# A change to a kernel

A Trainium2 kernel in raw Bass. Each change is traced through the code before it is run; then its result is given, and at the end why.

## The inputs

From the reference program:

~~~python
kernel_name = 'mk_vit_tower_d1_tok_img768_r4_e8acd8'
~~~

The reference program's inputs, by name, type and shape:

~~~text
x: float32 [64, 3, 224, 224]
L0_tok_freq_weight_h: float32 [16]
L0_tok_freq_weight_w: float32 [9]
L0_tok_proj_w: float32 [192, 432]
L0_tok_proj_b: float32 [192]
L0_tok_cls_token: float32 [1, 1, 192]
L0_tok_position_embeddings: float32 [1, 197, 192]
L0_attn_A_re: float32 [192, 64]
L0_attn_A_im: float32 [192, 64]
L0_attn_B_mat: float32 [192, 64]
L0_attn_C_mat: float32 [192, 64]
L0_attn_delta: float32 [192]
L0_ffn_router_w: float32 [192, 8]
L0_ffn_w_gate: float32 [8, 192, 192]
L0_ffn_w_up: float32 [8, 192, 192]
L0_ffn_w_down: float32 [8, 192, 192]
L0_ffn_ws_gate: float32 [192, 768]
L0_ffn_ws_up: float32 [192, 768]
L0_ffn_ws_down: float32 [768, 192]
L0_ffn_sg_w: float32 [192, 1]
L0_ffn_sg_b: float32 [1]
~~~

## The kernel

This version passes the check below. Parts that the changes do not touch are left out, as marked.

~~~python
from contextlib import ExitStack
import numpy as np
import concourse.bass as bass
from concourse import mybir
F32 = mybir.dt.float32
F16 = mybir.dt.float16
U32 = mybir.dt.uint32
ALU = mybir.AluOpType
ACT = mybir.ActivationFunctionType
B, C, IMG, P = 64, 3, 224, 16
SIDE = IMG // P
NPATCH = SIDE * SIDE
HALF = NPATCH // 2
SEQ = NPATCH + 1
D = 192
# ... lines 16 to 19 left out
NST = 64
E, HE, HS = 8, 192, 768
# ... lines 22 to 34 left out
CG = 8
NCG = D // CG
TC = NPATCH
DQ = DH // 2
SKIP = KL - SEQ
RW = SKIP + 1 + HALF + TC
AREA = max(12 * GT, NPATCH * DQ)
NEARLY = AREA // (CG * TC)
NTOK = B * SEQ
BT, NT = 512, 4
LAST_NT = 3
NBLK = NTOK // BT + 1
# ... lines 47 to 50 left out
XW = 2 * D
RX = XW + 8
W_SHARED = 4 * HS + NSH * D
W_EXPERT = 4 * HE + 2 * D
W_COLS = W_SHARED + E * W_EXPERT
UNIT = BT
# ... lines 57 to 59 left out
XROWS = FILL + NFILL * UNIT
OUT_ROWS = NTOK + UNIT
NTILE = (NBLK - 1) * NT + LAST_NT
HELD = NPATCH * DQ // D
OWN = 8
# ... lines 65 to 73 stand in the diff
STRAIGHT = MIN_UNITS - 2
def pixel_fold():
    pairs, selfs = [], []
# ... lines 77 to 86 left out
def dft_constants():
    first, _, npairs, rest = pixel_fold()
# ... lines 89 to 139 left out
    at, step = n * CG * RW, (2 * RW, CG // 2)
# ... lines 141 to 144 left out
def embed(nc, io, u, area, taps, pairs, resid, mixed, consts, early_in, row_out, yc, spare, weights):
    with ExitStack() as ctx:
        def sb(name, shape, dt=F32):
            return ctx.enter_context(nc.sbuf_tensor(name, shape, dt))
        def sem(name):
            return ctx.enter_context(nc.semaphore(name))
# ... lines 151 to 177 left out
        parts = ((0, ready, slice(0, ready * CG // 2)), (ready, NCG, slice(128 - (NCG - ready) * CG // 2, 128)))
# ... lines 179 to 184 left out
        add = sb("add", [HALF, 2, D])
# ... lines 186 to 209 left out
        block = ctx.enter_context(nc.Block())
        @block.sync
        def _(sp):
# ... lines 213 to 272 left out
        def _(act):
# ... lines 274 to 362 left out
        def _(pool):
            def rstd(g):
                i = g % NH
                pool.wait_ge(s["ve_ready"], g + 1)
                if g >= NH:
                    pool.wait_ge(s["u_ready"], g - NH + 1)
                nc.gpsimd.tensor_tensor(rs[i][:], ve[i][:], mhalf[:], ALU.pow).then_inc(s["rs_ready"], 1)
                pool.wait_ge(s["rs_ready"], g + 1)
                nc.gpsimd.tensor_tensor(nb[i][:], nm[i][:], rs[i][:], ALU.mult).then_inc(s["nb_ready"], 1)
            nc.gpsimd.memset(zero[:], 0.0).then_inc(s["pool_ready"], 1)
            nc.gpsimd.memset(mhalf[:], -0.5).then_inc(s["pool_ready"], 1)
            pool.wait_ge(s["pool_ready"], 2)
            pool.wait_ge(s["cmv_ready"], 1)
            nc.gpsimd.tensor_scalar(cve[:], cmv[:, 1:2], EPS, None, ALU.add).then_inc(s["cve_ready"], 1)
            pool.wait_ge(s["cve_ready"], 1)
            nc.gpsimd.tensor_tensor(crs[:], cve[:], mhalf[0:3, 0], ALU.pow).then_inc(s["cve_ready"], 1)
            def pair(part):
                at = parts[part][2]
                pool.wait_ge(s["sp_in"], 16 * (5 + part))
                pool.wait_ge(s["es_ready"], NG // QG)
                nc.gpsimd.tensor_copy(paired[at].rearrange("p t w -> p w t"), raw[at]).then_inc(s["pool_ready"], 1)
            for g in range(NG):
                rstd(g)
                if g in (KG + NK - 2, NG - 2):
                    pool.wait_ge(s["nb_ready"], g + 1)
                    pair(int(g == NG - 2))
                    pool.wait_ge(s["pool_ready"], 3 + int(g == NG - 2))
        @block.tensor
        def _(pe):
# ... lines 392 to 401 left out
            def tap_products(g, m):
                half, n = divmod((g - KG) * GI + m, NCG // 2)
                part = slice(half * NST, (half + 1) * NST)
# ... lines 405 to 446 left out
        def _(dve):
            n = [0]
            def step(ins):
                n[0] += 1
                ins.then_inc(s["vector_done"], 1)
                dve.wait_ge(s["vector_done"], n[0])
# ... lines 453 to 549 left out
            def finish(g):
                i = g % NH
                if g >= NH and by_act(g) < GI:
                    dve.wait_ge(s[f"h_out{i}"], 32 * (g // NH))
                    dve.wait_ge(s["u_ready"], g - NH + 1)
                for m in range(GI - by_act(g)):
                    dve.wait_ge(s["tokens_ready"], GI * g + m + 1)
                    nc.vector.scalar_tensor_tensor(
                        out=h[i][:, m].rearrange("p k d -> p (k d)"), in0=ps[0:HALF, GI * (g % 2) + m, 0:2 * D],
                        scalar=1.0 / SCALE, in1=add[:].rearrange("p k d -> p (k d)"),
                        op0=ALU.mult, op1=ALU.add).then_inc(s["h_dve"], 1)
                for name, count in all_evictions(g):
                    if count:
                        dve.wait_ge(s[name], count)
                if g >= 1:
                    dve.wait_ge(s["mv_ready"], g)
                for n in range(2 * GI):
                    last = nc.vector.bn_stats(st[:, n], h[i][:, n // 2, n % 2])
                last.then_inc(s["stats_ready"], 1)
                dve.wait_ge(s["stats_ready"], g + 1)
                if g >= NH:
                    dve.wait_ge(s["nb_ready"], g - NH + 1)
                for n in range(2 * GI):
                    last = nc.vector.bn_aggr(mv[i][:, n], st[:, n])
                last.then_inc(s["mv_ready"], 1)
                dve.wait_ge(s["mv_ready"], g + 1)
                nc.vector.tensor_scalar(nm[i][:], mv[i][:, :, 0:1], -1.0, None, ALU.mult)
                nc.vector.tensor_scalar(ve[i][:], mv[i][:, :, 1:2], EPS, None, ALU.add).then_inc(s["ve_ready"], 1)
# ... lines 578 to 634 left out
def mix(nc, u, area, y_stored, pairs, mixed, early_in, row_out, spare, block_stored, io, weights):
    with ExitStack() as ctx:
        def sb(name, shape, dt=F32):
            return ctx.enter_context(nc.sbuf_tensor(name, shape, dt))
        def sem(name):
            return ctx.enter_context(nc.semaphore(name))
# ... lines 641 to 649 left out
        block = ctx.enter_context(nc.Block())
# ... lines 651 to 653 left out
        def _(sp):
            def load(n):
                if n < HG:
                    load_toeplitz(sp, pairs, early[n % NEARLY], n, early_in[n % NEARLY])
                else:
                    load_toeplitz(sp, pairs, t[n % NTAP], n, t_in[n % NTAP])
            for n in range(HG, HG + NTAP):
                load(n)
            for n in range(NEARLY, HG):
                sp.wait_ge(conv1, n - NEARLY + 1)
                load(n)
            for n in range(HG + NTAP, NCG):
                sp.wait_ge(conv1, n - NTAP + 1)
                load(n)
            for n in range(2):
                load_weights(sp, io, weights, n)
            sp.wait_ge(row_out, 16 * 4)
        @block.tensor
        def _(pe):
            for n in range(NCG):
                if n < HG:
                    tile = early[n % NEARLY]
                    pe.wait_ge(early_in[n % NEARLY], 32 * (n // NEARLY + 1))
                else:
                    tile = t[n % NTAP]
                    pe.wait_ge(t_in[n % NTAP], 32 * ((n - HG) // NTAP + 1))
                for bank, (done, used) in enumerate(((conv0, y0), (conv1, y1))):
                    if n >= 2:
                        pe.wait_ge(used, n - 1)
                    for c in range(2 * bank, 2 * bank + 2):
                        col = (c % 2) * TC
                        for q in range(2):
                            o = ps[q * B:(q + 1) * B, 2 * (n % 2) + bank, col:col + TC]
                            nc.tensor.matmul(o, u[0:HALF + 1, 0, :, channel(n, q, c)], tile[:, q, c // 2, ::-1, c % 2],
                                             start=True, stop=False)
                        for q in range(2):
                            o = ps[q * B:(q + 1) * B, 2 * (n % 2) + bank, col + HALF:col + TC]
                            last = nc.tensor.matmul(o, u[0:HALF, 1, :, channel(n, q, c)],
                                                    tile[0:HALF, q, c // 2, ::-1, c % 2][:, 0:HALF],
                                                    start=False, stop=True)
                    last.then_inc(done, 1)
# ... lines 695 to 700 left out
        def _(act):
            for n in range(NCG):
                if n == HG:
                    act.wait_ge(y0, HG)
                    act.wait_ge(y1, HG)
                    store_mixed(act, y[0], mixed, 0, block_stored, 0, FIRST_IMAGES)
                act.wait_ge(conv0, n + 1)
                nc.scalar.mul(out_view(n, 0), sums(n, 0), 1.0 / SCALE).then_inc(y0, 1)
            act.wait_ge(y0, NCG)
            act.wait_ge(y1, NCG)
            store_mixed(act, y[1], mixed, 1, block_stored, 0, BLOCK_IMAGES)
            store_mixed(act, y[1], mixed, 1, y_stored, BLOCK_IMAGES, FIRST_IMAGES)
        @block.vector
        def _(dve):
            for n in range(NCG):
                dve.wait_ge(conv1, n + 1)
                nc.vector.tensor_scalar(out_view(n, 1), sums(n, 1), 1.0 / SCALE, None, ALU.mult).then_inc(y1, 1)
# ... lines 718 to 720 left out
def load_weights(queue, io, weights, n):
    at, width = weight_pieces()[n]
    queue.dma_start(weights["stage"][n % 2][:, 0:width], io["w_all"][:, at:at + width]).then_inc(weights["in"][n % 2], 16)
def load_constants(nc, io, ctx):
    def sb(name, shape, dt=F32):
        return ctx.enter_context(nc.sbuf_tensor(name, shape, dt))
    k = {"w_r": sb("wrf", [128, 2, E + 1]),
# ... lines 728 to 733 left out
         "in": ctx.enter_context(nc.semaphore("const_in"))}
    return k
def feed_forward(nc, io, spare, area, block_stored, y_stored, weights, resid, mixed, routed, parts, out, consts):
    with ExitStack() as ctx:
        t = {"w": [ctx.enter_context(nc.sbuf_tensor(f"ffn_w_{n}", [128, W_COLS], F16)) for n in ("hi", "lo")],
             "ident": consts["ident"],
             "units": ctx.enter_context(nc.sbuf_tensor("units", [128, 2, NU], U32)),
             "expert": ctx.enter_context(nc.sbuf_tensor("expert", [128, NU], F32)),
             "pairs": ctx.enter_context(nc.sbuf_tensor("pairs", [128, 1], U32)),
             "xt": [ctx.enter_context(nc.sbuf_tensor(f"xt{i}", [128, 3, BT], F16)) for i in range(XR)],
# ... lines 744 to 752 stand in the diff
    w = t["w"]
    wa = [x[:, 0:2 * HS].rearrange("p (k h) -> p k h", k=2) for x in w]
    wb = [x[:, 2 * HS:4 * HS].rearrange("p (k h) -> p k h", k=2) for x in w]
    wd = [x[:, 4 * HS:W_SHARED].rearrange("p (m d) -> p m d", m=NSH) for x in w]
    return wa, wb, wd
def sums_of(t, b, nt):
    n = b * NT
# ... lines 760 to 771 stand in the diff
        wr = [sb(f"wr_{n}", [128, 2, E + 1], F16) for n in ("hi", "lo")]
        wrf, tri, ids, ctab = (consts[n] for n in ("w_r", "tri", "ids", "ctab"))
        ones = sb("ones", [128, 128], F16)
        fields, _ = table_fields()
        def const(name, shape="p n -> p n", **kw):
# ... lines 777 to 781 left out
        eps = sb("eps2", [128, NT, 1])
# ... lines 783 to 789 left out
        NR = 3
# ... lines 791 to 801 left out
        words = [x[:, :, XW // 2:RX // 2] for x in rows_w]
# ... lines 803 to 813 left out
        carry = sb("carry", [128, 1])
# ... lines 815 to 823 left out
        units = sb("units_of", [128, E])
# ... lines 825 to 830 left out
        rowf = sb("rowf", [128, NU])
        colf = sb("colf", [128, NU])
        pairs2 = sb("pairs2", [128, NU // 2])
        pairf = sb("pairf", [128, 1])
        sg = [sb(f"sg{i}", [128, BT]) for i in range(2)]
        hf = [sb(f"hf{i}", [128, BT]) for i in range(2)]
        hh = [sb(f"hh{i}", [128, BT], F16) for i in range(2)]
        hl = [sb(f"hl{i}", [128, BT], F16) for i in range(2)]
        psg = ctx.enter_context(nc.psum_tensor("psg", [128, 2, 512], F32))
        psu = ctx.enter_context(nc.psum_tensor("psu", [128, 2, 512], F32))
# ... lines 841 to 854 stand in the diff
        def schedule(body):
            at = 0
            for p, n in enumerate(PACE):
                body(p, at, n)
                at += n
            assert at == NSH * NOW
        def turn(p):
            return 2 if p and PACE[p - 1] == 4 else 1
# ... lines 863 to 870 stand in the diff
                    sp.dma_start(yin[q][:, 0:nt, c * DQ:(c + 1) * DQ],
                                 rows(mixed[c], b, nt)).then_inc(s[f"rows_in{q}"], 16)
            def stage_in(n):
                if n >= 2:
                    sp.wait_ge(s["stage_lo"], n - 1)
                load_weights(sp, io, weights, n)
            sp.wait_ge(block_stored, 64)
# ... lines 878 to 880 left out
            sp.wait_ge(y_stored, 32)
# ... lines 882 to 887 left out
            for b in range(NBLK - 2):
                sp.wait_ge(s["h2_ready"], b + 1)
                if (b + 3) * BT > FIRST_IMAGES * SEQ:
                    sp.wait_ge(s["spare_out"], 32)
                    sp.wait_ge(s["area_out"], 64)
# ... lines 893 to 899 left out
            sp.wait_ge(s["fill_ready"], 1)
            for n in range(NFILL):
                sp.dma_start(routed[FILL + n * UNIT:FILL + (n + 1) * UNIT].rearrange("(t p) d -> p t d", p=128),
                             fill).then_inc(s["fillers"], 16)
            sp.dma_start(out[NTOK:OUT_ROWS].rearrange("(t p) d -> p t d", p=128),
                         fill[:, :, 0:XW // 2].bitcast(F32)).then_inc(s["fillers"], 16)
            sp.wait_ge(s["base_ready"], 1)
            for e in range(E):
                at = nc.sync.value_load(base_u[0:1, e:e + 1], min_val=e * CAP, max_val=e * CAP + NTOK)
# ... lines 909 to 916 stand in the diff
                    if c == 2 and b:
                        pe.wait_ge(s["ranks_read"], b)
                    for t in range(nt):
                        o = px16[c // 2][:, (c % 2) * BT + t * 128:(c % 2) * BT + (t + 1) * 128]
                        last = nc.tensor.transpose(o, xs[b % NR][:, t, c * 128:(c + 1) * 128], ident[:])
# ... lines 922 to 933 left out
            def ranks(b):
                pe.wait_ge(s["oh_ready"], b + 1)
# ... lines 936 to 953 left out
            def down(c):
# ... lines 955 to 966 left out
                last.then_inc(s["down"], 1)
            pe.wait_ge(consts["in"], 96)
            pe.wait_ge(s["wr_ready"], 1)
# ... lines 970 to 972 left out
            pe.wait_ge(s["stage_lo"], 3)
            def body(p, at, n):
                for i in range(n):
# ... lines 976 to 979 left out
                    if c == 2:
                        pe.wait_ge(s["stage_lo"], 4)
                    if c >= 2:
                        down(c - 2)
                    if i == 2 and p + 1 < NBLK:
                        transposes(p + 1, tiles(p + 1))
                    if i == 3 and p + 1 < NBLK:
                        router(p + 1, tiles(p + 1))
# ... lines 988 to 995 stand in the diff
            nc.scalar.copy(wr[0][:], wrf[:]).then_inc(s["wrf_hi"], 1)
            def normal(b, nt):
# ... lines 998 to 1003 left out
            def x_high(b, nt):
                act.wait_ge(s["xn_ready"], b + 1)
                if b >= NR:
                    act.wait_ge(s["xt_ps"], 2 * (b - NR) + 2)
                    act.wait_ge(s[f"sent{b % NR}"], SENT * (b // NR))
                nc.scalar.copy(xs[b % NR][:, 0:nt, 0:D], xn[:, 0:nt]).then_inc(s["xhi_ready"], 1)
            def x_out(b, nt):
# ... lines 1011 to 1018 left out
                nc.scalar.copy(xt[b % XR][:, 2, 0:nt * 128], px16[1][:, 0:nt * 128]).then_inc(s["xt_a"], 1)
# ... lines 1020 to 1032 left out
            def stage_high(n):
                at, width = pieces[n]
                act.wait_ge(staged[n % 2], 16 * (n // 2 + 1))
                nc.scalar.mul(w[0][:, at:at + width], stage[n % 2][:, 0:width], SCALE).then_inc(s["stage_hi"], 1)
# ... lines 1037 to 1042 left out
            def body(p, at, n):
                r = p + 1
                for i in range(n):
# ... lines 1046 to 1049 left out
                    if i == 0 and r < NBLK:
                        normal(r, tiles(r))
                        x_high(r, tiles(r))
                    if i == 1:
                        tanh(p, tiles(p))
                    if i == 2 and r < NBLK:
                        x_out(r, tiles(r))
                    if i == 3 and staged_at(p):
# ... lines 1058 to 1065 stand in the diff
            nc.gpsimd.memset(oh[:], 0.0).then_inc(s["memsets"], 1)
            pool.wait_ge(s["memsets"], 4)
            def rstd(b, nt):
# ... lines 1069 to 1083 left out
            def send(b, t):
                q = b % NR
                if t == 0:
                    pool.wait_ge(s["slots_ready"], b + 1)
                    if b:
                        pool.wait_ge(s["carried"], b)
                    nc.gpsimd.tensor_tensor(carry[:], eps[:, 0], eps[:, 0], ALU.add).then_inc(s["carried"], 1)
                for k in range(2):
                    nc.gpsimd.indirect_dma_start(
                        out=routed[:, :], out_offset=bass.IndirectOffsetOnAxis(ap=slot[q][:, k, t:t + 1], axis=0),
                        in_=rows_w[q][:, t, :], in_offset=None, bounds_check=XROWS - 1,
                        oob_is_err=False).then_inc(s[f"sent{q}"], 16)
# ... lines 1096 to 1099 left out
            def body(p, at, n):
                a = p + 2
                if p == NBLK - 1:
                    pool.wait_ge(s["stage_lo"], len(pieces))
                    nc.gpsimd.memset(fill.bitcast(F32), 0.0).then_inc(s["fill_clear"], 1)
                send(p, 0)
                send(p, 1)
                if a < NBLK:
                    rstd(a, tiles(a))
                send(p, 2)
                if a < NBLK:
                    x_low(a, tiles(a))
# ... lines 1112 to 1122 stand in the diff
            nc.vector.tensor_tensor(wr[1][:], wrf[:], wr[0][:], ALU.subtract).then_inc(s["wr_ready"], 1)
            def add(b, q, nt):
                dve.wait_ge(s[f"rows_in{q}"], 40 * (b - q) + 80)
                if b * NT >= OWN:
                    early = b * NT < OWN + SPARE
                    dve.wait_ge(s["spare_out" if early else "area_out"], 32 if early else 64)
# ... lines 1129 to 1143 left out
            def step(ins, b, k):
                ins.then_inc(s["route"], 1)
                dve.wait_ge(s["route"], ROUTE * b + k)
# ... lines 1147 to 1167 left out
                    nc.vector.tensor_tensor(oh[:, 0:NT], hot[:, 0], hot[:, 1], ALU.add).then_inc(s["oh_ready"], 1)
                else:
                    nc.vector.tensor_tensor(both[:], hot[:, 0], hot[:, 1], ALU.add).then_inc(s["last_block"], 1)
                    dve.wait_ge(s["last_block"], 1)
                    mask = valid[:, 1].unsqueeze(2).to_broadcast([128, NT, E])
                    nc.vector.tensor_tensor(oh[:, 0:NT], both[:], mask, ALU.mult).then_inc(s["oh_ready"], 1)
# ... lines 1174 to 1204 left out
                    nc.vector.tensor_tensor(slotf[:, :, 0:nt], slotf[:, :, 0:nt], away, ALU.add).then_inc(s["last_block"], 1)
# ... lines 1206 to 1208 left out
                nc.vector.tensor_copy(slot[q][:, :, 0:nt], slotf[:, :, 0:nt]).then_inc(s["slots_ready"], 1)
            def unit_table():
                k = [1]
                def step(ins):
                    k[0] += 1
                    ins.then_inc(s["table"], 1)
                    dve.wait_ge(s["table"], k[0])
                X = mybir.AxisListType.X
                nc.vector.tensor_copy(base_u[:], base[:]).then_inc(s["base_ready"], 1)
# ... lines 1218 to 1232 left out
                step(nc.vector.tensor_reduce(rowf[:], gj[:], op=ALU.add, axis=X))
                step(nc.vector.tensor_scalar(t["expert"][:], t["expert"][:], 1.0, None, ALU.subtract))
                nc.vector.scalar_tensor_tensor(out=rowf[:], in0=const("unit"), scalar=float(UNIT), in1=rowf[:],
# ... lines 1236 to 1248 stand in the diff
                dve.wait_ge(s["u_ps"], c + 1)
                if c >= 2:
                    dve.wait_ge(s["hl_ready"], c - 1)
                nc.vector.scalar_tensor_tensor(out=hf[i][:], in0=psu[:, i], scalar=1.0 / SCALE, in1=sg[i][:],
                                               op0=ALU.mult, op1=ALU.mult).then_inc(s["hf_ready"], 1)
            def low(c):
                dve.wait_ge(s["hh_ready"], c + 1)
                nc.vector.tensor_tensor(hl[c % 2][:], hf[c % 2][:], hh[c % 2][:],
                                        ALU.subtract).then_inc(s["hl_ready"], 1)
            def token_out(b):
                dve.wait_ge(s["down"], NSH * (b + 1))
                for i in range(NT):
# ... lines 1261 to 1264 left out
                    if i % 2:
                        last.then_inc(s["out_ready"], 1)
            nc.vector.tensor_copy(base[:], const("cap")).then_inc(s["table"], 1)
            dve.wait_ge(s["table"], 1)
            def stage_low(n):
                at, width = pieces[n]
                dve.wait_ge(s["stage_hi"], n + 1)
# ... lines 1272 to 1281 left out
            def body(p, at, n):
                r = p + 1
                for i in range(n):
# ... lines 1285 to 1302 left out
                    if i == 3 and r == NBLK:
                        dve.wait_ge(s["fill_clear"], 1)
                        nc.vector.tensor_copy(fill[:, :, XW // 2:XW // 2 + 1],
                                              ids[:, NBLK * NT:(NBLK + 1) * NT].unsqueeze(2)
                                              ).then_inc(s["fill_ready"], 1)
                        unit_table()
# ... lines 1309 to 1350 stand in the diff
            for i in range(STRAIGHT):
                body(i, i % 2)
            with eng.Fori(STRAIGHT // 2, n) as j:
                for i in range(2):
                    body(2 * j + i, i)
        def table(eng, row, i):
            lo, hi = ((0, XROWS - UNIT), (W_SHARED, W_SHARED + (E - 1) * W_EXPERT))[row]
            return eng.value_load(t["units"][0:1, row, bass.ds(i, 1)], min_val=lo, max_val=hi)
# ... lines 1359 to 1367 stand in the diff
                at = table(nc.sync, 0, i)
                sp.dma_start(xu[q][:], routed[bass.ds(at, UNIT)].rearrange("(t p) d -> p t d", p=128)
# ... lines 1370 to 1379 stand in the diff
                wait(pe, "xt_a", i)
                for c in range(3):
                    for k in range(NT):
                        o = px16[c // 2][:, (c % 2) * UNIT + k * 128:(c % 2) * UNIT + (k + 1) * 128]
                        last = nc.tensor.transpose(o, x16[q][:, k, c * 128:(c + 1) * 128], ident[:])
                    if c:
                        last.then_inc(s["xt_ps"], 1)
            def up(i, q):
# ... lines 1388 to 1392 left out
                pe.wait_ge(s["begun"], 1)
                for k, (ps, done) in enumerate(((psg, "g_ps"), (psu, "u_ps"), (psc, "c_ps"))):
# ... lines 1395 to 1399 left out
                    last.then_inc(s[done], 1)
            def down(i, q):
                col = table(nc.tensor, 1, i)
                wait(pe, "y_d", i)
                wait(pe, "y_a", i)
                pe.wait_ge(s["h0l_ready"], i + 1)
                pe.wait_ge(s["h1l_ready"], i + 1)
                pe.wait_ge(s["begun"], 1)
                prods = ((h0h, 0, 4 * HE), (h0h, 1, 4 * HE), (h0l, 0, 4 * HE), (h1s, 0, 4 * HE + D),
                         (h1s, 1, 4 * HE + D))
                for k in range(NT):
                    o = pso[:, k // 2, (k % 2) * D:(k % 2 + 1) * D]
                    for m, (h, part, off) in enumerate(prods):
                        last = nc.tensor.matmul(o, h[q][:, k * 128:(k + 1) * 128],
                                                w[part][:, bass.ds(col + off, D)],
# ... lines 1415 to 1420 stand in the diff
                if not (isinstance(i, int) and i == 0):
# ... lines 1422 to 1430 stand in the diff
                nc.scalar.copy(xt[q][:, 2], px16[1][:, 0:UNIT]).then_inc(s["xt_a"], 1)
            def y_out(i, q):
                act.wait_ge(s["down"], i + 1)
                wait(act, f"sent{q}", 32 * (i - q))
# ... lines 1435 to 1437 left out
                last.then_inc(s["y_a"], 1)
            x_out(0, 0)
            def body(i, q):
# ... lines 1441 to 1447 left out
                wait(act, "down", i - 1)
                nc.scalar.copy(h0h[q][:], h0[q][:]).then_inc(s["h0h_ready"], 1)
                x_out(i + 1, 1 - q)
                act.wait_ge(s["h1_ready"], i + 1)
                nc.scalar.copy(h1s[q][S], h1[q][S]).then_inc(s["h1h_ready"], 1)
                if not (isinstance(i, int) and i == 0):
# ... lines 1454 to 1462 stand in the diff
                pool.wait_ge(s["y_d"], i + 1)
                wait(pool, "turn", i)
                nc.gpsimd.tensor_tensor(carry[:], const[:], const[:], ALU.add).then_inc(s["turn"], 1)
                for k in range(NT):
                    nc.gpsimd.indirect_dma_start(
                        out=parts[:, :], out_offset=bass.IndirectOffsetOnAxis(ap=token[q][:, k:k + 1], axis=0),
                        in_=y[q][:, k, :], in_offset=None, bounds_check=2 * NTOK - 1,
                        oob_is_err=False).then_inc(s[f"sent{q}"], 16)
            nc.gpsimd.memset(const[:], 0.0).then_inc(s["const_ready"], 1)
            nc.gpsimd.memset(span[:], float(NTOK)).then_inc(s["const_ready"], 1)
            pool.wait_ge(s["const_ready"], 2)
            def body(i, q):
                if not (isinstance(i, int) and i == 0):
# ... lines 1476 to 1486 stand in the diff
                nc.vector.tensor_copy(words[:, bass.ds(i * NT, NT)], xu[q][:, :, XW // 2:RX // 2]
                                      ).then_inc(s["words_ready"], 1)
            def meta(i, q):
                dve.wait_ge(s["words_ready"], i + 1)
                word = words[:, bass.ds(i * NT, NT)]
# ... lines 1492 to 1500 left out
                wait(dve, f"sent{q}", 32 * (i - q))
                wait(dve, "y_a", i - 1)
# ... lines 1503 to 1509 left out
            def y_out(i, q):
# ... lines 1511 to 1516 left out
                last.then_inc(s["y_d"], 1)
            dve.sem_inc(s["begun"], 1)
            dve.wait_ge(s["const_ready"], 2)
# ... lines 1520 to 1535 left out
                if not (isinstance(i, int) and i == 0):
                    meta(i - 1, 1 - q)
                    y_out(i - 1, 1 - q)
# ... lines 1539 to 1575 stand in the diff
                if b == NBLK - 1:
                    old = (NBLK - 1) * BT - LAST_START
                    sp.dma_start(out[LAST_START + old:LAST_START + 128], sums[old:128, 0]).then_inc(stored, 16)
                    lo, sums = 1, sums[:, 1:]
                    n[0] += 1
                rows = out[start(b) + lo * 128:start(b) + tiles(b) * 128].rearrange("(t p) d -> p t d", p=128)
                sp.dma_start(rows, sums).then_inc(stored, 16)
                n[0] += 1
            for b in range(NBLK):
                if b >= RING:
                    store(b - RING)
                nt = tiles(b)
                for k in range(2):
                    at = k * NTOK + start(b)
                    sp.dma_start(y[b % RING][:, k, 0:nt], parts[at:at + nt * 128].rearrange("(t p) d -> p t d", p=128)
                                 ).then_inc(y_in[b % RING], 16)
# ... lines 1592 to 1599 stand in the diff
                    pe.wait_ge(hf_ready, c - 1)
                for k, (ps, done) in enumerate(((psg, g_ps), (psu, u_ps))):
                    cols = slice(m * 128, (m + 1) * 128)
                    prods = ((wa[0], 0), (wa[1], 0), (wa[0], 2), (wb[0], 1), (wb[1], 1))
                    for a, (wt, x) in enumerate(prods):
                        last = nc.tensor.matmul(ps[:, c % 2, 0:nt * 128], wt[:, k, cols],
                                                xt[b % XR][:, x, 0:nt * 128], start=(a == 0), stop=(a == 4))
                    last.then_inc(done, 1)
# ... lines 1608 to 1613 stand in the diff
                    o = pso[:, k // 2, (k % 2) * D:(k % 2 + 1) * D]
                    prods = ((hh, 0), (hh, 1), (hl, 0))
                    for a, (hx, i) in enumerate(prods):
# ... lines 1617 to 1619 left out
                last.then_inc(down_ps, 1)
            for c in range(CHUNKS + 2):
                if c < CHUNKS:
# ... lines 1623 to 1630 stand in the diff
                    act.wait_ge(g_ps, c + 1)
                    if c >= 2:
                        act.wait_ge(hf_ready, c - 1)
                    nc.scalar.activation(sg[c % 2][:, 0:n], psg[:, c % 2, 0:n], ACT.Silu,
                                         scale=1.0 / SCALE).then_inc(sg_ready, 1)
                if c >= 1:
                    n = place(c - 1)[2] * 128
                    act.wait_ge(hf_ready, c)
# ... lines 1639 to 1653 stand in the diff
                dve.wait_ge(u_ps, c + 1)
                if c >= 2:
                    dve.wait_ge(hl_ready, c - 1)
                nc.vector.scalar_tensor_tensor(out=hf[i][:, 0:n], in0=psu[:, i, 0:n], scalar=1.0 / SCALE,
                                               in1=sg[i][:, 0:n], op0=ALU.mult, op1=ALU.mult).then_inc(hf_ready, 1)
            def low(c):
                i, n = c % 2, place(c)[2] * 128
                dve.wait_ge(hh_ready, c + 1)
                nc.vector.tensor_tensor(hl[i][:, 0:n], hf[i][:, 0:n], hh[i][:, 0:n],
                                        ALU.subtract).then_inc(hl_ready, 1)
            def token_out(b):
                dve.wait_ge(down_ps, NSH * (b - NOW + 1))
                for i in range(tiles(b)):
# ... lines 1667 to 1670 left out
                    if i % 2 or i == tiles(b) - 1:
                        last.then_inc(out_ready, 1)
            def combine(b):
                i = b % RING
                dve.wait_ge(pair_added, b + 1)
                if b >= NOW:
                    dve.wait_ge(out_ready, 2 * (b - NOW + 1))
                sums = sums_of(t, b, tiles(b))
                nc.vector.tensor_tensor(sums, sums, y[i][:, 0, 0:tiles(b)], ALU.add).then_inc(all_added, 1)
            done = 0
            for c in range(CHUNKS):
                hidden(c)
                if c:
# ... lines 1684 to 1696 stand in the diff
    resid = nc.dram_tensor("resid", (NTOK, D), F32, kind="Internal").ap()
    mixed = nc.dram_tensor("mixed", (4, NTOK, DQ), F32, kind="Internal").ap()
    routed = nc.dram_tensor("routed", (XROWS, RX // 2), U32, kind="Internal").ap()
    parts = nc.dram_tensor("parts", (2 * NTOK, D), F32, kind="Internal").ap()
    with ExitStack() as outer:
        y_stored = outer.enter_context(nc.semaphore("y_stored"))
        area = outer.enter_context(nc.sbuf_tensor("area", [128, AREA], F32))
        spare = outer.enter_context(nc.sbuf_tensor("spare", [128, NPATCH * DQ], F32))
        consts = load_constants(nc, io, outer)
        weights = {"stage": [outer.enter_context(nc.sbuf_tensor(f"stage{i}", [128, W_EXPERT], F32)) for i in range(2)],
                   "in": [outer.enter_context(nc.semaphore(f"stage_in{i}")) for i in range(2)]}
        block_stored = outer.enter_context(nc.semaphore("block_stored"))
        row_out = outer.enter_context(nc.semaphore("row_out"))
        early_in = [outer.enter_context(nc.semaphore(f"early_in{i}")) for i in range(NEARLY)]
# ... lines 1711 to 1751 left out
def layout(inputs):
    g = {k.replace("L0_", ""): np.asarray(v) for k, v in inputs.items()}
    first, second, _, rest = pixel_fold()
# ... lines 1755 to 1792 left out
def kernel(**inputs):
# ... lines 1794 to 1797 left out
    arrays, io = {}, {}
    for name, a in layout(inputs).items():
        arrays[f"in_{name}_dram"] = a
        io[name] = nc.dram_tensor(f"in_{name}_dram", a.shape, _mybir.dt.from_np(a.dtype), kind="ExternalInput").ap()
# ... lines 1802 to 1805 left out
~~~

## The check

Each version is built for the chip and then run in the instruction-level simulator with its race detector on. The run must end, and the outputs must be finite and agree with the reference within bounds. A version can fail by a data race, a semaphore race, a deadlock, NaN or inf, wrong values, a read of memory that it has not written, or a refusal by the build. The simulator fills memory that was never written with NaN and refuses most reads of bytes that still belong to an earlier tile.

## Change 1, to the kernel above

~~~diff
--- before.py
+++ after.py
@@ -65,9 +65,9 @@
 SPARE = HELD // NT * NT
 NOWHERE = 1 << 22
 NU = 60
-NLATE = 5
+NLATE = 6
 NOW = NBLK - NLATE
-PACE = [5, 5, 4] * ((NBLK - 1) // 3) + [8]
+PACE = [5, 4, 5, 4, 4] * 4 + [5, 4, 5, 4] + [8]
 XR = 8
 MAX_UNITS = 2 * NTOK // UNIT + E
 MIN_UNITS = -(-2 * NTOK // UNIT)
@@ -744,9 +744,37 @@
              "alpha": [ctx.enter_context(nc.sbuf_tensor(f"alpha{i}", [128, NT], F32)) for i in range(XR)],
              "sums": [ctx.enter_context(nc.sbuf_tensor("sums", [128, OWN, D], F32))[:]]
              + [x[:, 0:HELD * D].rearrange("p (t d) -> p t d", d=D) for x in (spare, area)]}
-        shared_expert(nc, io, t, spare, area, block_stored, y_stored, weights, resid, mixed, routed, out, consts)
-        routed_experts(nc, t, weights, routed, parts)
-        finish(nc, t, weights, parts, out)
+        sems = {name: ctx.enter_context(nc.semaphore(name)) for name in
+                ("units_ready", "ranks_read", "out_ready", "sent0", "sent1", "sent2", "r_sent0", "r_sent1", "r_y_a", "r_y_d")}
+        shared = shared_expert(nc, io, ctx, sems, t, spare, area, block_stored, y_stored, weights, resid, mixed, routed, out, consts)
+        experts = routed_experts(nc, ctx, sems, t, weights, routed, parts)
+        end = finish(nc, ctx, sems, t, weights, parts, out)
+        block = ctx.enter_context(nc.Block())
+        @block.sync
+        def _(sp):
+            shared["sync"](sp)
+            n = experts["sync"](sp)
+            end["sync"](sp, n)
+        @block.tensor
+        def _(pe):
+            shared["tensor"](pe)
+            n = experts["tensor"](pe)
+            end["tensor"](pe, n)
+        @block.scalar
+        def _(act):
+            shared["scalar"](act)
+            experts["scalar"](act)
+            end["scalar"](act)
+        @block.gpsimd
+        def _(pool):
+            shared["gpsimd"](pool)
+            experts["gpsimd"](pool)
+            end["gpsimd"](pool)
+        @block.vector
+        def _(dve):
+            shared["vector"](dve)
+            experts["vector"](dve)
+            end["vector"](dve)
 def tiles(b):
     return NT if b < NBLK - 1 else LAST_NT if b == NBLK - 1 else 0
 def shared_weights(t):
@@ -760,12 +788,12 @@
     part = 0 if n < OWN else 1 if n < OWN + SPARE else 2
     at = n - (0, OWN, OWN + SPARE)[part]
     return t["sums"][part][:, at:at + nt]
-def shared_expert(nc, io, t, spare, area, block_stored, y_stored, weights, resid, mixed, routed, out, consts):
+def shared_expert(nc, io, outer, sems, t, spare, area, block_stored, y_stored, weights, resid, mixed, routed, out, consts):
     with ExitStack() as ctx:
         def sb(name, shape, dt=F32):
             return ctx.enter_context(nc.sbuf_tensor(name, shape, dt))
         def sem(name):
-            return ctx.enter_context(nc.semaphore(name))
+            return outer.enter_context(nc.semaphore(name))
         w, ident = t["w"], t["ident"]
         wa, wb, wd = shared_weights(t)
         xt, alpha = t["xt"], t["alpha"]
@@ -841,14 +869,14 @@
         psx = ctx.enter_context(nc.psum_tensor("psx", [128, 2, 512], F32))
         pso = ctx.enter_context(nc.psum_tensor("pso", [128, 2, 512], F32))
         px16 = [psx[:, i].bitcast(F16) for i in range(2)]
-        names = ("spare_out", "area_out", "oh_ready", "rank_ps", "ranks_read", "slots_ready", "last_block",
-                 "sent0", "sent1", "sent2", "carried", "table", "fill_clear", "fill_ready", "base_ready", "fillers", "stage_hi", "stage_lo", "wrf_hi", "wr_ready", "memsets",
+        names = ("spare_out", "area_out", "oh_ready", "rank_ps", "slots_ready", "last_block",
+                 "carried", "table", "fill_clear", "fill_ready", "base_ready", "fillers", "stage_hi", "stage_lo", "wrf_hi", "wr_ready", "memsets",
                  "rows_in0", "rows_in1", "h2_ready", "stats_ready", "mv_ready", "nm_ready", "ve_ready", "rs_ready", "nb_ready", "xn_ready",
                  "xhi_ready", "xlo_ready", "xt_ps", "xt_0", "xt_a", "lg_ps", "lg_ready", "route", "th_ready",
                  "g_ps", "u_ps", "sg_ready", "hf_ready",
-                 "hh_ready", "hl_ready", "down", "out_ready")
+                 "hh_ready", "hl_ready", "down")
         s = {name: sem("b_" + name) for name in names}
-        block = ctx.enter_context(nc.Block())
+        s.update((name, sems[name]) for name in ("units_ready", "ranks_read", "out_ready", "sent0", "sent1", "sent2"))
         ROUTE = 10
         SENT = 32 * NT
         SHIFT = LAST_START
@@ -863,8 +891,7 @@
         def rows(dram, b, nt):
             at = b * BT if nt == NT else SHIFT
             return dram[bass.ds(at, nt * 128)].rearrange("(t p) d -> p t d", p=128)
-        @block.sync
-        def _(sp):
+        def sync(sp):
             def load(b, q, nt):
                 sp.dma_start(hin[q][:, 0:nt], rows(resid, b, nt)).then_inc(s[f"rows_in{q}"], 16)
                 for c in range(4):
@@ -909,8 +936,9 @@
                 sp.dma_start(routed[bass.ds(at, UNIT)].rearrange("(t p) d -> p t d", p=128),
                              fill).then_inc(s["fillers"], 16)
             sp.wait_ge(s["fillers"], 16 * (NFILL + 1 + E))
-        @block.tensor
-        def _(pe):
+            for q in range(NR):
+                sp.wait_ge(s[f"sent{q}"], 32 * sum(tiles(b) for b in range(q, NBLK, NR)))
+        def tensor(pe):
             def transposes(b, nt):
                 pe.wait_ge(s["xlo_ready"], b + 1)
                 for c in range(3):
@@ -988,8 +1016,7 @@
             schedule(body)
             for c in (NSH * NOW - 2, NSH * NOW - 1):
                 down(c)
-        @block.scalar
-        def _(act):
+        def scalar(act):
             act.wait_ge(consts["in"], 96)
             nc.scalar.mul(wrf[:], wrf[:], SCALE).then_inc(s["wrf_hi"], 1)
             act.wait_ge(s["wrf_hi"], 1)
@@ -1058,8 +1085,7 @@
                         stage_high(staged_at(p))
             schedule(body)
             high(NSH * NOW - 1)
-        @block.gpsimd
-        def _(pool):
+        def gpsimd(pool):
             nc.gpsimd.memset(mhalf[:], -0.5).then_inc(s["memsets"], 1)
             nc.gpsimd.memset(eps[:], EPS).then_inc(s["memsets"], 1)
             nc.gpsimd.memset(ones[:], 1.0).then_inc(s["memsets"], 1)
@@ -1112,11 +1138,7 @@
                 if tiles(p) == NT:
                     send(p, 3)
             schedule(body)
-            for q in range(NR):
-                tiles_sent = sum(tiles(b) for b in range(q, NBLK, NR))
-                pool.wait_ge(s[f"sent{q}"], 32 * tiles_sent)
-        @block.vector
-        def _(dve):
+        def vector(dve):
             dve.wait_ge(s["memsets"], 4)
             dve.wait_ge(consts["in"], 96)
             dve.wait_ge(s["wrf_hi"], 2)
@@ -1236,13 +1258,13 @@
                                                op0=ALU.mult, op1=ALU.add)
                 step(nc.vector.tensor_scalar(colf[:], t["expert"][:], float(E - 1), None, ALU.min))
                 step(nc.vector.tensor_scalar(colf[:], colf[:], float(W_EXPERT), float(W_SHARED), ALU.mult, ALU.add))
-                nc.vector.tensor_copy(t["units"][:, 0], rowf[:])
-                nc.vector.tensor_copy(t["units"][:, 1], colf[:])
+                nc.vector.tensor_copy(t["units"][:, 0], rowf[:]).then_inc(s["units_ready"], 1)
+                nc.vector.tensor_copy(t["units"][:, 1], colf[:]).then_inc(s["units_ready"], 1)
                 step(nc.vector.tensor_tensor(pairs2[:], start[:, E:E + 1].to_broadcast([128, NU // 2]),
                                              const("even"), ALU.is_gt))
                 step(nc.vector.tensor_reduce(pairf[:], pairs2[:], op=ALU.add, axis=X))
                 step(nc.vector.tensor_scalar(pairf[:], pairf[:], 1.0, None, ALU.subtract))
-                step(nc.vector.tensor_copy(t["pairs"][:], pairf[:]))
+                nc.vector.tensor_copy(t["pairs"][:], pairf[:]).then_inc(s["units_ready"], 1)
             def hidden(c):
                 i = c % 2
                 dve.wait_ge(s["sg_ready"], c + 1)
@@ -1309,42 +1331,45 @@
             schedule(body)
             low(NSH * NOW - 1)
             token_out(NOW - 1)
-def routed_experts(nc, t, weights, routed, parts):
+        return {"sync": sync, "tensor": tensor, "scalar": scalar, "gpsimd": gpsimd, "vector": vector}
+def routed_experts(nc, outer, sems, t, weights, routed, parts):
     with ExitStack() as ctx:
         def sb(name, shape, dt=F32):
             return ctx.enter_context(nc.sbuf_tensor("unit_" + name, shape, dt))
         w, ident = t["w"], t["ident"]
         H1 = HE - 128
-        xu = [sb(f"xu{i}", [128, NT, RX // 2], U32) for i in range(2)]
-        x16 = [x[:].bitcast(F16) for x in xu]
-        xt = [sb(f"xtu{i}", [128, 3, UNIT], F16) for i in range(2)]
-        token = [sb(f"token{i}", [128, NT], U32) for i in range(2)]
-        words = sb("words", [128, NU * NT, 4], U32)
+        const = sb("const", [128, 1])
+        carry = sb("carry", [128, 1])
         gates = [sb(f"gates{i}", [128, NT]) for i in range(2)]
         span = sb("span", [128, NT])
         shift = sb("shift", [128, NT])
         gate1 = sb("gate_part", [128, NT])
+        token = [sb(f"token{i}", [128, NT], U32) for i in range(2)]
+        xu = [sb(f"xu{i}", [128, NT, RX // 2], U32) for i in range(2)]
+        x16 = [x[:].bitcast(F16) for x in xu]
+        xt = [sb(f"xtu{i}", [128, 3, UNIT], F16) for i in range(2)]
+        words = sb("words", [128, NU * NT, 4], U32)
         sg0, sg1 = (weights["stage"][0][:, i * UNIT:(i + 1) * UNIT] for i in range(2))
         h0 = [sb(f"h0_{i}", [128, UNIT]) for i in range(2)]
         h1 = [sb(f"h1_{i}", [128, UNIT]) for i in range(2)]
         h0h = [sb(f"h0h{i}", [128, UNIT], F16) for i in range(2)]
         h0l = [sb(f"h0l{i}", [128, UNIT], F16) for i in range(2)]
         h1s = [sb(f"h1s{i}", [128, UNIT], F16) for i in range(2)]
-        const = sb("const", [128, 1])
-        carry = sb("carry", [128, 1])
         y = [sb(f"yu{i}", [128, NT, D]) for i in range(2)]
         psg = ctx.enter_context(nc.psum_tensor("u_gate", [128, 512], F32))
         psu = ctx.enter_context(nc.psum_tensor("u_up", [128, 512], F32))
         psc = ctx.enter_context(nc.psum_tensor("u_short", [128, 512], F32))
+        ctx.enter_context(nc.psum_tensor("u_unused", [128, 512], F32))
         psx = ctx.enter_context(nc.psum_tensor("u_turn", [128, 2, 512], F32))
         pso = ctx.enter_context(nc.psum_tensor("u_out", [128, 2, 512], F32))
         px16 = [psx[:, i].bitcast(F16) for i in range(2)]
         names = ("x_in0", "x_in1", "xt_ps", "xt_d", "xt_a", "words_ready", "parts_ready", "meta", "g_ps", "u_ps", "c_ps", "sg0_ready",
                  "sg1_ready", "h0_ready", "h1_ready", "h0h_ready", "h0l_ready", "h1h_ready", "h1l_ready", "down",
-                 "y_a", "y_d", "sent0", "sent1", "turn", "begun", "const_ready")
-        s = {name: ctx.enter_context(nc.semaphore("r_" + name)) for name in names}
-        block = ctx.enter_context(nc.Block())
-        def pairs(eng):
+                 "turn", "begun", "const_ready")
+        s = {name: outer.enter_context(nc.semaphore("r_" + name)) for name in names}
+        s.update((name, sems["r_" + name]) for name in ("sent0", "sent1", "y_a", "y_d"))
+        def pairs(eng, queue):
+            queue.wait_ge(sems["units_ready"], 3)
             return eng.value_load(t["pairs"][0:1, 0:1], min_val=MIN_UNITS // 2 - 1,
                                   max_val=(MAX_UNITS + 1) // 2 - 1) + 1
         def schedule(n, eng, body):
@@ -1359,9 +1384,8 @@
         def wait(eng, name, value):
             if not (isinstance(value, int) and value <= 0):
                 eng.wait_ge(s[name], value)
-        @block.sync
-        def _(sp):
-            n = pairs(nc.sync)
+        def sync(sp):
+            n = pairs(nc.sync, sp)
             def load(i, q):
                 wait(sp, "xt_ps", 2 * (i - 1))
                 wait(sp, "words_ready", i - 1)
@@ -1370,10 +1394,11 @@
                              ).then_inc(s[f"x_in{q}"], 16)
             schedule(n, sp, load)
             load(2 * n, 0)
-        @block.tensor
-        def _(pe):
-            n = pairs(nc.tensor)
+            return n
+        def tensor(pe):
+            n = pairs(nc.tensor, pe)
             pe.wait_ge(s["begun"], 1)
+            pe.wait_ge(sems["ranks_read"], NBLK)
             def transposes(i, q):
                 pe.wait_ge(s[f"x_in{q}"], 8 * (i - q) + 16)
                 wait(pe, "xt_d", i)
@@ -1415,6 +1440,7 @@
                                                 start=(m == 0 and k % 2 == 0), stop=(m == 4), skip_group_check=True)
                 last.then_inc(s["down"], 1)
             transposes(0, 0)
+            pe.wait_ge(sems["out_ready"], 2 * NOW)
             def body(i, q):
                 up(i, q)
                 transposes(i + 1, 1 - q)
@@ -1422,9 +1448,9 @@
                     down(i - 1, 1 - q)
             schedule(n, pe, body)
             down(2 * n - 1, 1)
-        @block.scalar
-        def _(act):
-            n = pairs(nc.scalar)
+            return n
+        def scalar(act):
+            n = pairs(nc.scalar, act)
             S = slice(128 - H1, 128)
             def x_out(i, q):
                 act.wait_ge(s["xt_ps"], 2 * i + 2)
@@ -1454,9 +1480,8 @@
                     y_out(i - 1, 1 - q)
             schedule(n, act, body)
             y_out(2 * n - 1, 1)
-        @block.gpsimd
-        def _(pool):
-            n = pairs(nc.gpsimd)
+        def gpsimd(pool):
+            n = pairs(nc.gpsimd, pool)
             def send(i, q):
                 pool.wait_ge(s["meta"], i + 1)
                 pool.wait_ge(s["y_a"], i + 1)
@@ -1476,11 +1501,8 @@
                     send(i - 1, 1 - q)
             schedule(n, pool, body)
             send(2 * n - 1, 1)
-            for q in range(2):
-                pool.wait_ge(s[f"sent{q}"], 64 * n)
-        @block.vector
-        def _(dve):
-            n = pairs(nc.vector)
+        def vector(dve):
+            n = pairs(nc.vector, dve)
             S = slice(128 - H1, 128)
             def keep_words(i, q):
                 dve.wait_ge(s[f"x_in{q}"], 8 * (i - q) + 16)
@@ -1539,37 +1561,42 @@
             schedule(n, dve, body)
             meta(2 * n - 1, 1)
             y_out(2 * n - 1, 1)
-def finish(nc, t, weights, parts, out):
+        return {"sync": sync, "tensor": tensor, "scalar": scalar, "gpsimd": gpsimd, "vector": vector}
+def finish(nc, outer, sems, t, weights, parts, out):
     with ExitStack() as ctx:
         def sb(name, shape, dt=F32):
             return ctx.enter_context(nc.sbuf_tensor("end_" + name, shape, dt))
         def sem(name):
-            return ctx.enter_context(nc.semaphore("e_" + name))
+            return outer.enter_context(nc.semaphore("e_" + name))
         RING = 5
         wa, wb, wd = shared_weights(t)
         xt, alpha = t["xt"], t["alpha"]
-        y = [sb(f"part{i}", [128, 2, NT, D]) for i in range(RING)]
+        y = [sb(f"part{i}", [128, 2, NT, D]) for i in range(RING - 1)]
+        sb("gap", [128, 40])
         sg = [weights["stage"][0][:, i * BT:(i + 1) * BT] for i in range(2)]
         hf = [weights["stage"][1][:, i * BT:(i + 1) * BT] for i in range(2)]
         hh = [sb(f"hh{i}", [128, BT], F16) for i in range(2)]
         hl = [sb(f"hl{i}", [128, BT], F16) for i in range(2)]
+        y.append(sb(f"part{RING - 1}", [128, 2, NT, D]))
         psg = ctx.enter_context(nc.psum_tensor("end_gate", [128, 2, 512], F32))
         psu = ctx.enter_context(nc.psum_tensor("end_up", [128, 2, 512], F32))
+        ctx.enter_context(nc.psum_tensor("end_unused", [128, 2, 512], F32))
         pso = ctx.enter_context(nc.psum_tensor("end_out", [128, 2, 512], F32))
         y_in = [sem(f"y_in{i}") for i in range(RING)]
         pair_added, all_added, stored = sem("pair_added"), sem("all_added"), sem("stored")
         g_ps, u_ps, sg_ready, hf_ready, hh_ready, hl_ready, down_ps, out_ready = (
             sem(n) for n in ("g_ps", "u_ps", "sg_ready", "hf_ready", "hh_ready", "hl_ready", "down_ps", "out_ready"))
-        block = ctx.enter_context(nc.Block())
         CHUNKS = NSH * NLATE
+        FIRST_COMBINED = 6
         def place(c):
             j, m = divmod(c, NSH)
             return NOW + j, m, tiles(NOW + j)
         def start(b):
             return b * BT if b < NBLK - 1 else LAST_START
-        @block.sync
-        def _(sp):
+        def sync(sp, units):
             n = [0]
+            for q in range(2):
+                sp.wait_ge(sems[f"r_sent{q}"], 64 * units)
             def store(b):
                 sp.wait_ge(all_added, b + 1)
                 sums, lo = sums_of(t, b, tiles(b)), 0
@@ -1592,8 +1619,7 @@
             for b in range(NBLK - RING, NBLK):
                 store(b)
             sp.wait_ge(stored, 16 * n[0])
-        @block.tensor
-        def _(pe):
+        def tensor(pe, units):
             def up(c):
                 b, m, nt = place(c)
                 if c >= 2:
@@ -1608,6 +1634,9 @@
             def down(c):
                 b, m, nt = place(c)
                 pe.wait_ge(hl_ready, c + 1)
+                if c == 0:
+                    pe.wait_ge(sems["r_y_d"], 2 * units)
+                    pe.wait_ge(sems["r_y_a"], 2 * units)
                 for k in range(nt):
                     if m == 0 and k % 2 == 0 and c:
                         pe.wait_ge(out_ready, 2 * (b - NOW - 1) + k // 2 + 1)
@@ -1623,8 +1652,7 @@
                     up(c)
                 if c >= 2:
                     down(c - 2)
-        @block.scalar
-        def _(act):
+        def scalar(act):
             for c in range(CHUNKS + 1):
                 if c < CHUNKS:
                     n = place(c)[2] * 128
@@ -1639,15 +1667,13 @@
                     if c >= 3:
                         act.wait_ge(down_ps, c - 2)
                     nc.scalar.copy(hh[(c - 1) % 2][:, 0:n], hf[(c - 1) % 2][:, 0:n]).then_inc(hh_ready, 1)
-        @block.gpsimd
-        def _(pool):
+        def gpsimd(pool):
             for b in range(NBLK):
                 i, nt = b % RING, tiles(b)
                 pool.wait_ge(y_in[i], 32 * (b // RING + 1))
                 nc.gpsimd.tensor_tensor(y[i][:, 0, 0:nt], y[i][:, 0, 0:nt], y[i][:, 1, 0:nt],
                                         ALU.add).then_inc(pair_added, 1)
-        @block.vector
-        def _(dve):
+        def vector(dve):
             def hidden(c):
                 i, n = c % 2, place(c)[2] * 128
                 dve.wait_ge(sg_ready, c + 1)
@@ -1684,13 +1710,14 @@
                     low(c - 1)
                 if c % NSH == 1 and c > NSH:
                     token_out(NOW + c // NSH - 1)
-                elif c >= 2:
+                while done < (c + 1 - FIRST_COMBINED) * 4 // 5:
                     combine(done)
                     done += 1
             low(CHUNKS - 1)
             token_out(NBLK - 1)
             for b in range(done, NBLK):
                 combine(b)
+        return {"sync": sync, "tensor": tensor, "scalar": scalar, "gpsimd": gpsimd, "vector": vector}
 def build(nc, io, out):
     taps = nc.dram_tensor("taps", (D, RW), F32, kind="Internal").ap()
     pairs = nc.dram_tensor("tap_pairs", (D // 2, RW, 2), F32, kind="Internal").ap()
~~~

### Trace

1. Hunks in order:
 - `NLATE` 5 to 6, and a new `PACE`.
 - Three Blocks become one; ten semaphores (`units_ready`, `ranks_read`, `out_ready`, `sent0..2`, `r_sent0/1`, `r_y_a/d`) are shared.
 - `shared_expert` keeps its semaphores in the outer stack, while its SBUF and PSUM are released on return.
 - The waits on `sent{q}` move from Pool to SP.
 - `unit_table` increments `units_ready` three times.
 - `routed_experts`: small tiles move first, PSUM gets `u_unused`, `pairs` waits for `units_ready`, and PE waits for `ranks_read` and `out_ready`.
 - `finish`: a `gap` tile, `part4` last, `end_unused`, SP waits on `r_sent`, PE waits on `r_y_d` and `r_y_a`.
 - The `combine` pacing changes.

2. Does `PACE` meet its assertion? NTOK = 64*197 = 12608, so NBLK = 25 and NOW = 19. NSH = 6, and 6*19 = 114. The new list has 20+4+1 = 25 entries and sums to 88+18+8 = 114. Each body has at least four trips, so every printed `i == 3` branch is reached.

3. Is the `xt` ring of 8 still deep enough? Block r overwrites block r-8. The tightest is r = 24 at p = 23: `at` = 102, and block 16 needs chunks 96 to 101. PE issues `transposes(24)` at i = 2, after those chunks, and `x_out` waits for `xt_ps`. Matmuls complete in program order by the Trainium skill's TensorE page, so the readers are finished. Blocks 19..24 take slots 3,4,5,6,7,0, all distinct.

4. `turn(p)` gives 2 after a pace of 4. The old list never had 4 followed by 4; the new one has this at every group's end (p = 4). Its users are in lines left out, so whether one needs i = 4 cannot be decided here. The same holds for the exact place where `alpha` is written.

5. Semaphores: 43 shared-only, 27 routed, 16 in `finish` with only its own counted, plus 10 and a few outer ones. That is near 110, below the 256 on the core, of which some are reserved. Each name carries its prefix or is drawn from `sems` once.

6. Can routed work start on incomplete tables? The increments are two for `units` and one for `pairs`, and every engine waits for 3 before `value_load`. The removed `step` on `pairs` was the last in `unit_table`; nothing printed after it depends on that local count.

7. Routed tiles now overlay shared tiles without a barrier. Pool's memsets of `const` and `span` hit the first bytes, where `wr` and `ones` stood. Their PE readers are the router and ranks, which precede the last slots and hence `units_ready`. Is SP's first load into `xu` too early? SP first waits for all fillers and for each `sent{q}`; sent0 is 32*(8*4+3) = 1120, which matches blocks 0,3,...,24. Thus the row and slot reads are finished. The chunk buffers `sg`, `hf`, `hh`, `hl` were allocated after three row tiles of 3136 bytes, beyond where `xu` ends.

8. Routed `xt` is written after `transposes(0, 0)`. PE reaches this after shared `down(113)`; with `hl_ready` chains, the earlier hidden reads are finished. In PSUM, both versions of `psx` occupy banks 4 and 5, and PE waits for `ranks_read` at 25. Routed `up` starts after `out_ready` 38: `token_out` gives two per block, 2*19 = 38. Is there a cycle? DVE's `token_out(18)` needs `down` 114, already issued by PE before that wait. None.

9. The `finish` overlay: assuming 32-byte rounding, the small tiles take 288 bytes, `xu` ends at 6560, `xt` at 12704, `words` at 16544, `h0` at 20640 and `h1` at 24736. Four parts of 6144 plus 160 bytes of `gap` is also 24736. So `hh` lies on `h0h`, `hl` on `h0l`, and `part4` on `h1s` and `y`. ScalarE's first `hh` copy follows `hf_ready` 1, which follows PE's `up(0)`, issued after routed `down(2n-1)`. The `h0h` and `h0l` readers have therefore finished.

10. The parts are loaded by SP after `r_sent{q}` reaches 64*n: n units per parity, four DMAs, 16 each. The last sends follow `y_a` and `y_d` of 2n, hence all reads of `h0`, `h1` and `h1s`. The extra unit 2n is loaded, transposed and copied to `xt[0]` before the last `y_out` on those engines; its `xt_d` and `xt_a` need no separate wait, since ScalarE and VectorE queues are strict FIFO and a later increment follows.

11. Pool's last `carry` write increments `turn` (2n) and nobody waits for that value; `part0` overwrites it. Could they race? The same Pool stream then issues the sends SP waits for. Printed code uses this instruction as the step before the DMAs. The Trainium skill warns that consecutive Pool instructions are no barrier between cores, so this is the least firmly shown edge, though several microseconds of DMA lie between.

12. PSUM in `finish`: `psg` banks 0-1, `psu` 2-3, `pso` 6-7. Routed gate, up and short are 0, 1, 2; their last reads precede `h0l_ready` and `h1l_ready`, awaited by the last routed `down`. The first `finish` `down` waits for 2*units of both evictions before bank 6.
 `sg[0]` and `sg[1]` reuse `stage[0]`, read by DVE before `h0l_ready` and `h1l_ready`.

13. Does `combine` meet its own token output too late? CHUNKS = 36. At c = 7, 2*4//5 = 1 gives `combine(0)`. `combine(19)` needs (c-5)*4//5 = 20, so c = 30; `token_out(19)` ran at c = 7. At c = 35 the bound is 24: `combine(23)`, after `token_out(23)` at c = 31. Block 24 comes after the loop, and its three tiles increment at i = 1 and 2, the two awaited. `sums` written by the shared phase reach DVE through PE's `out_ready` wait and later increments.

14. SP's ring: `store(b-5)` needs `combine(b-5)`, which needs only loads already issued. No cycle forms.

15. Nothing printed yields a fault. The riskiest new access is SP's load of `part0..4` over routed tiles, closed by `sp.wait_ge(sems[f"r_sent{q}"], 64 * units)`. What remains open is the unseen use of `turn(p)` with two paces of 4 in a row, and the final `carry` write. The forecast is a pass.

Verdict before the run: it passes the check (chance of passing: 71 in 100).

### Result

The version failed with a data race.

~~~text
RaceCondition: Single-core race (core 0)
WRITE(unit_xu0) without proper synchronization with prior op READ(eps2) which is Pool instruction #390, but this WRITE is only synchronized with Pool instructions through #389. The current op is SDMA packets on HWDGE queue of SP (qSPDynamicHW) engines 0,1,2,3,4,5,6,7,8,9,10,11,12,13,14,15 (#331 on engine 0).
Prior Instruction I-19208 :  PL TensorTensor wait:S[b_carried]>=24 out=[dt.float32@carry_set:[[1, 128], [1, 1]]] in=[dt.float32@eps2_set:[[4, 128], [1, 1]], dt.float32@eps2_set:[[4, 128], [1, 1]]] op=AluOpType.add  update:S[b_carried]++1
Current Instruction I-3305 :  SP DMACopy out=[dt.uint32@unit_xu0_set:[[784, 128], [196, 4], [1, 196]], R64[SP_bcreg0_lo:SP_bcreg0_hi]] in=[dt.uint32@routed_set:R[SP_tmp_3303][[196, 128], [25088, 4], [1, 196]], R64[SP_bcreg0_lo:SP_bcreg0_hi]] queue=qSPDynamicHW mode=Copy oob_is_err=True cce_op=AluOpType.bypass single_packet=False ant_dge_precooked=True  update:S[r_x_in0]+=16
~~~

## Trying a fix

The WRITE is SP's first load of `unit_xu0`. The READ of `eps2` is Pool #390, the `carry` add in `send(24, 0)`: it waits for `b_carried` 24 and raises it to 25, which nobody awaits. Step 7 took SP's new `sent{q}` waits as enough, but they show that the scatters landed, not that this earlier compute instruction completed, hence "through #389". The single Block removed the barrier that had covered it, and `xu0` overlays `eps2`. `send` runs for blocks 0 to 24, so SP must await `carried` 25. SP is the right place because its load is the overwriting access. Step 11 left the same slip open in `routed_experts`: sends 0 to 2n-1 raise `turn` to 2n, unawaited, before `part0` covers the small `carry` and `const` tiles.

~~~diff
--- before.py
+++ after.py
@@ -939,4 +939,5 @@
             for q in range(NR):
                 sp.wait_ge(s[f"sent{q}"], 32 * sum(tiles(b) for b in range(q, NBLK, NR)))
+            sp.wait_ge(s["carried"], NBLK)
         def tensor(pe):
             def transposes(b, nt):
@@ -1395,4 +1396,5 @@
             schedule(n, sp, load)
             load(2 * n, 0)
+            sp.wait_ge(s["turn"], 2 * n)
             return n
         def tensor(pe):
~~~

SP now orders both overlaying loads after Pool's last add of each phase. Pool reaches `carried` 25 and `turn` 2n without any later SP load, so neither wait closes a cycle, and both are the final counts. No memory or semaphore is added. The remaining risk is a race that the first one hid, in the overlays of left-out tiles, in the last routed unit or in the unseen users of `turn(p)`. That leaves a pass more likely than not. Chance of passing: 72 in 100.

The patched version passed the check.

The run confirms that the reported race is gone and that the wait for `carried` closes no cycle. The `turn` wait was not tested alone, so its need is not proven by a run; the patched version was not run on a chip. The patch cures the fault. It gives up only SP's freedom to run ahead of two adds.

## Why change 1 failed

The deciding rule comes from the Trainium skill's GPSIMD page: completion of a Pool instruction gates whatever waits on that instruction's semaphore; it does not hold back the next Pool instruction. Before the change, the boundary of each phase's own `nc.Block()` likely protected the reused bytes.

No printed line uses the value in `carry`, so whether a late read would harm a result is unclear. A late write is another matter: it could damage a tile laid over `carry`.

The trace in hindsight. Step 7 failed: the count of 1120 on `sent0` does show the row and slot reads of the scatters finished, but the step then treated SP as free to load. It checked the DMA sources but not the Pool add beside them. The printed lines show that add and that nobody awaits its last increment; the exact place of `eps2` under `xu0` depends partly on left-out lines, and the race report names the pair.

Step 11 met the same pattern in the routed `carry` and `turn`, cited the no-barrier warning, then let "several microseconds of DMA lie between" stand in for a semaphore. Time is not an order. That gap is real in the failing version's code but was not the pair reported; the patched version closes it with `sp.wait_ge(s["turn"], 2 * n)`.

Step 5 also miscounts: its 27 routed names include the four shared ones. The own names are 23, so the listed total is 43 + 23 + 16 + 10 = 92, still below the 256 on the core, of which some are reserved. Given the race that step 7 missed, step 15's "Nothing printed yields a fault" is false. Step 15 also calls the load of `part0..4` closed by the `r_sent{q}` wait, which does not cover the last routed `carry` add.

To carry over. When a barrier is removed and tiles overlay released ones, order each new writer, directly or through a chain of waits, after the last instructions on every engine that touch the old bytes. To the race detector, a completed DMA issued later on the Pool queue does not prove that an earlier compute instruction has finished, unless a wait or an explicit drain before the issue of that DMA had shown it.
